# A change to a kernel

A Trainium2 kernel in Tile for eight cores. Each change is traced through the code before it is run; then its result is given, and at the end why.

## The inputs

From the reference program:

~~~python
kernel_name = 'mk_audio_tower_d1_tok_aud1d512_400009'
~~~

The reference program's inputs, by name, type and shape, before any split over the cores:

~~~text
x: bfloat16 [32, 160000]
L0_attn_W_Q: bfloat16 [8, 512, 64]
L0_attn_W_K: bfloat16 [8, 512, 64]
L0_attn_W_V: bfloat16 [8, 512, 64]
L0_attn_W_G: bfloat16 [512, 512]
L0_attn_W_O: bfloat16 [512, 512]
L0_attn_gn_weight: bfloat16 [512]
L0_attn_gn_bias: bfloat16 [512]
L0_ffn_W: bfloat16 [256, 512]
L0_ffn_B_param: bfloat16 [256, 512]
L0_ffn_attn_cos: bfloat16 [256, 512]
L0_ffn_attn_sin: bfloat16 [256, 512]
L0_ffn_proj_cos_w: bfloat16 [512, 256]
L0_ffn_proj_sin_w: bfloat16 [512, 256]
~~~

## The kernel

This version passes the check below. Lines that stand in the diff are not repeated here, as marked.

~~~python
import math
from contextlib import ExitStack
import numpy as np
import ml_dtypes
from concourse import mybir
import concourse.bass as bass
BF = mybir.dt.bfloat16
F32 = mybir.dt.float32
I32 = mybir.dt.int32
I16 = mybir.dt.int16
ACT = mybir.ActivationFunctionType
ALU = mybir.AluOpType
AX = mybir.AxisListType.X
NB, S, D, H, DH, NN = 4, 313, 512, 8, 64, 256
P = 105
SP = 315
TP = 106
FC = np.array([0.0, 0.1532, 0.2637, 0.3713, 0.4763, 0.5776, 0.6745, 0.7654, 0.8473, 0.9168, 0.9685, 0.9965])
FS = np.array([0.1111, 0.2217, 0.3315, 0.4394, 0.5444, 0.646, 0.7424, 0.8305, 0.9064, 0.9641, 0.9959])
NE, NO = len(FC), len(FS)
NK = NE + NO
NJ = 16
XMAX = math.sqrt(511.0)
TURN = 65536.0
def input_shard_spec():
    r = ("core_a", "core_b", "hbm")
    return {
        "x": (r, None),
        "L0_ffn_W": (None, r),
        "L0_ffn_B_param": (None, r),
        "L0_ffn_attn_cos": (None, r),
        "L0_ffn_attn_sin": (None, r),
    }
def _interp():
    xs = XMAX * np.cos(np.linspace(0, np.pi / 2, 700))
    w = np.sin(np.linspace(0, np.pi / 2, 500))
    pts, mats = [], []
    for f, nodes, off in ((np.cos, FC, 0.0), (np.sin, FS, 0.5)):
        target = f(np.outer(xs, w))
        lw = np.linalg.lstsq(f(np.outer(xs, nodes)), target, rcond=None)[0]
        xj = (np.arange(NJ) + off) / (NJ - 0.5) * XMAX * 1.5
        b = f(np.outer(xj, w))
        c = np.linalg.solve(b @ b.T + (7e-5) ** 2 * len(w) * np.eye(NJ), b @ lw.T)
        pts.append(xj)
        mats.append(c)
    return pts, mats
def _consts():
    k = np.arange(D)[:, None].astype(np.float64)
    t = np.arange(D)[None, :].astype(np.float64)
    dct = np.cos(np.pi * (2.0 * t + 1.0) * k / (2.0 * D)) * np.sqrt(2.0 / D)
    dct[0] = np.sqrt(1.0 / D)
    sv = (np.arange(0, DH, 2) + 0.4 * DH) / (1.4 * DH)
    pos = np.arange(SP).astype(np.float64)
    scale = sv[None, :] ** (pos / 512.0)[:, None]
    inv = 1.0 / 10000.0 ** (np.arange(DH // 2) / (DH // 2))
    ang = pos[:, None] * inv[None, :]
    tabs = []
    for sc in (scale, 1.0 / scale):
        for fn in (np.cos, np.sin):
# ... lines 60 to 78 stand in the diff
        xpos=bf(xpos),
        dm=bf(dm),
        ident=bf(np.eye(128)),
        fconst=np.ascontiguousarray(fconst).astype(np.float32),
    )
def kernel(tc, ins, outs):
    nc = tc.nc
    V, A, G, T = nc.vector, nc.scalar, nc.gpsimd, nc.tensor
    out = outs[0]
    groups = [list(range(8))]
    cst = {k: nc.inline_tensor(v, name=k) for k, v in _consts().items()}
# ... lines 90 to 107 stand in the diff
            nc.sync.dma_start(out=xn_[:, 0:2], in_=ins["x"][b, 0:2 * P * D].rearrange("(t p d) -> p t d", p=P, d=D))
# ... lines 109 to 154 stand in the diff
        s = keep.tile([128, 4, SP], BF, name="s")
        def prepare_weights():
# ... lines 157 to 171 stand in the diff
            for o in others:
                tc.add_manual_dep(inst.ins, o.ins.name, dep, reason="activation table phase")
            return inst
        def new_phase():
            ph_e.append([])
            ph_s.append([])
        def in_e(inst):
            if len(ph_s) > 1:
                after(inst, ph_s[-2])
            ph_e[-1].append(inst)
        def in_s(inst):
            after(inst, ph_e[-1])
            ph_s[-1].append(inst)
        def rstd_of(var, shape):
            n = shape[1]
            ve = small.tile(shape, F32, name="ve%d" % n)
            V.tensor_scalar(ve[:], var, 1e-5, None, ALU.add)
            r = small.tile(shape, F32, name="rs%d" % n)
            V.tensor_scalar(r[:].bitcast(I32), ve[:].bitcast(I32), -0.5, 1597463007.0, ALU.mult, ALU.add)
            q = small.tile(shape, F32, name="rq%d" % n)
            for _ in range(3):
                V.tensor_tensor(q[:], r[:], r[:], ALU.mult)
                V.scalar_tensor_tensor(q[:], q[:], -0.5, ve[:], ALU.mult, ALU.mult)
                V.scalar_tensor_tensor(r[:], q[:], 1.5, r[:], ALU.add, ALU.mult)
# ... lines 196 to 205 stand in the diff
            for t in range(3):
                st = small.tile([P, 6], F32, name="st" + tag)
                V.bn_stats(st[:], src[:, t])
                V.bn_aggr(mv[:, t], st[:])
            r = rstd_of(mv[:, :, 1], [P, 3])
            return mv, r
        def front(b, xn_, res):
            xT = a1.tile([128, 4, SP], BF, name="xT")
# ... lines 214 to 220 stand in the diff
            mv, r = layernorm_stats(h, "1")
            xln = a1.tile([P, 3, D], BF, name="xln")
            for t in range(3):
                V.tensor_scalar(xln[:, t], h[:, t], mv[:, t, 0:1], r[:, t:t + 1], ALU.subtract, ALU.mult)
            yield
            xnT = a1.tile([128, 4, SP], BF, name="xnT")
            transposed(xnT, xln)
            qk = []
            for wi, w in enumerate((wq, wk)):
# ... lines 230 to 236 stand in the diff
                pc = a1.tile([128, 2, 2, SP], BF, name="pc")
                pq = a1.tile([128, 2, 2, SP], BF, name="pq")
                flat = lambda ap: ap.rearrange("p e g s -> p (e g) s")
                V.tensor_tensor(flat(pc[:]), flat(raw[:]), xpos[:, 2 * wi].unsqueeze(1).to_broadcast([128, 4, SP]), ALU.mult)
                V.tensor_tensor(flat(pq[:]), flat(raw[:]), xpos[:, 2 * wi + 1].unsqueeze(1).to_broadcast([128, 4, SP]), ALU.mult)
                dst = a2.tile([128, 2, 2, SP], BF, name="qk%d" % wi)
                E = G if wi else V
                E.tensor_tensor(dst[:, 0], pc[:, 0], pq[:, 1], ALU.subtract)
                E.tensor_tensor(dst[:, 1], pc[:, 1], pq[:, 0], ALU.add)
                qk.append(dst)
# ... lines 247 to 253 stand in the diff
            res += [h, qk[0], qk[1], v, xnT]
# ... lines 255 to 261 stand in the diff
                in_e(A.activation(th[:], ps[:, :SP], ACT.Tanh, scale=0.5))
                V.scalar_tensor_tensor(sw[:, m], th[:], 1.0, ps[:, :SP], ALU.add, ALU.mult)
            return sw
        def scores(pr, q, k, sm):
# ... lines 266 to 272 stand in the diff
                        T.matmul(pss[j][:P, :S], lhsT=q[r0:r0 + 32, e, g, t * P:(t + 1) * P], rhs=k[r0:r0 + 32, e, g, 0:S], start=e == 0, stop=e == 1)
                for j in range(2):
                    hd = 2 * pr + j
                    V.reduce_max(nm[:, j, t:t + 1], pss[j][:P, :S], axis=AX, negate=True)
                    in_e(A.activation(pbufs[hd % 4][:, t, 0:S], pss[j][:P, :S], ACT.Exp, bias=nm[:, j, t:t + 1], accum_out=sm[:, t, hd:hd + 1]))
        def pv(pr, v, yu):
# ... lines 279 to 296 stand in the diff
            smf = sm[:].rearrange("p t h -> p (t h)")
            ri = small.tile([P, 24], F32, name="ri")
            V.reciprocal(ri[:], smf)
            sq = b1.tile([P, 24, DH], BF, name="sq")
            V.tensor_tensor(sq[:], yuf, yuf, ALU.mult)
            va = small.tile([P, 24], F32, name="va")
            V.reduce_sum(va[:], sq[:], axis=AX)
            V.tensor_tensor(va[:], va[:], ri[:], ALU.mult)
            V.scalar_tensor_tensor(va[:], va[:], 1.0 / DH, ri[:], ALU.mult, ALU.mult)
            rg = rstd_of(va[:], [P, 24])
            V.tensor_tensor(rg[:], rg[:], ri[:], ALU.mult)
            yn = b1.tile([P, 3, D], BF, name="yn")
# ... lines 309 to 315 stand in the diff
                    m = 2 * j + a
# ... lines 317 to 323 stand in the diff
            mv, r = layernorm_stats(h, "2")
            A.activation(h2a[:], h[:], ACT.Copy)
# ... lines 326 to 332 stand in the diff
        def tables():
            mine = prep1.tile([128, NK, 2, 128], BF, name="mine")
            nt = nat[:].rearrange("p i j d -> p i (j d)")
            w0 = prep1.tile([128, 128], F32, name="w0")
            V.scalar_tensor_tensor(w0[:], nt[:, 0], -1.0, nt[:, 0], ALU.mult, ALU.max)
            V.tensor_scalar(w0[:], w0[:], 1.0, None, ALU.add)
            V.reciprocal(w0[:], w0[:])
            nc.sync.dma_start(out=wdr[:, :], in_=w0[:])
            trig = prep1.tile([128, 2, 128], F32, name="trig")
            for i, ph in enumerate((0.25, 0.0)):
                y = prep1.tile([128, 128], F32, name="by%d" % i)
                V.tensor_scalar(y[:], nt[:, 1], 1.0 / (2 * math.pi), ph, ALU.mult, ALU.add)
                yi = prep1.tile([128, 128], I32, name="byi%d" % i)
                V.tensor_copy(yi[:], y[:])
                V.tensor_tensor(y[:], y[:], yi[:], ALU.subtract)
                in_s(A.activation(trig[:, i], y[:], ACT.Sin, scale=6.283185))
            oms = []
# ... lines 350 to 363 stand in the diff
            V.tensor_tensor(ab[:, 0], nt[:, 2], trig[:, 0], ALU.mult)
            V.tensor_tensor(ab[:, 1], nt[:, 3], trig[:, 1], ALU.mult)
# ... lines 366 to 379 stand in the diff
                    for (k0, k1, q) in ((0, NE, 0), (NE, NK, 2)):
                        kn = k1 - k0
                        V.tensor_tensor(
                            mine[:, k0:k1, :, n0:n0 + 8],
                            ps[:, :, k0:k1].rearrange("p n k -> p k n").unsqueeze(2).to_broadcast([128, kn, 2, 8]),
                            abT[:, q:q + 2, n0:n0 + 8].unsqueeze(1).to_broadcast([128, kn, 2, 8]),
                            ALU.mult)
                if c == 1:
                    yield
            with tc.collective(replica_groups=groups, shared_outs=[wall[:, :, :, :]], sems=1) as cc:
                (recv,) = cc.sems
                inc = cc.remote_dma_broadcast_einops(wall[:, :, :, :], mine[:].rearrange("p k o n -> p (k o n)"), remote_sem=recv, repeat="R (j d) f -> S j R d f", sizes={"j": 2})
                cc.wait_inc(recv, inc, acquire=[wall[:, :, :, :]])
# ... lines 393 to 447 stand in the diff
                    next(it)
                except StopIteration:
# ... lines 450 to 513 stand in the diff
~~~

## The check

Each version is built for the chip and then run in the instruction-level simulator with its race detector on. The run must end, and the outputs must be finite and agree with the reference within bounds. A version can fail by a data race, a semaphore race, a deadlock, NaN or inf, wrong values, a read of memory that it has not written, or a refusal by the build. The simulator fills memory that was never written with NaN and refuses most reads of bytes that still belong to an earlier tile. Tile gives a tile its slot at its first write; tiles of one tag take their slots in the order in which the code first writes them, while other ready work may be reordered; a deadlock over slots is found when the kernel is built. The race detector takes semaphore waits and drains, with what follows from them, as order. Queue order serves between TensorE's matmuls and transposes, except in the row-tile case below; on another engine it does not order a compute instruction's write after an earlier compute instruction's read, whatever the distance. It also counts as data races, when nothing orders them, two engines on one PSUM bank and 32-partition quadrant, reads included; two matmuls from different row tiles of one tiling mode into one bank and quadrant; and two Pool instructions in which different Q7 cores both read or both write the same 16 partitions, the cores being counted from each operand's start partition. A wait on an engine's compute instruction covers its earlier compute instructions. Most reads of SBUF or PSUM bytes last written under another tensor's name are refused, padding included.

## Change 1, to the kernel above

~~~diff
--- before.py
+++ after.py
@@ -60,19 +60,15 @@
             tabs.append(np.tile((fn(ang) * sc).T, (4, 1)))
     xpos = np.stack(tabs, axis=1)
     gam = 1.0 - np.exp(np.linspace(math.log(1.0 / 32), math.log(1.0 / 512), H))
-    p = np.arange(P)
-    tt = (np.arange(3)[None, :] * P + p[:, None])
-    s = np.arange(SP)
-    dist = np.abs(tt[:, :, None] - s[None, None, :])
-    dm = gam[None, :, None, None] ** dist[:, None]
-    dm = dm * (tt < S)[:, None, :, None]
+    dist = np.abs(np.arange(5 * P)[None, :] - 2 * P - np.arange(P)[:, None])
+    dm = gam[None, :, None] ** dist[:, None]
     pts, mats = _interp()
     cm = np.zeros((32, NK))
     cm[:NJ, :NE] = mats[0]
     cm[NJ:, NE:] = mats[1]
     sc = np.concatenate(pts) / (2 * np.pi)
     ph = np.concatenate([np.full(NJ, 0.25), np.zeros(NJ)])
-    fconst = np.concatenate([np.tile(cm, (4, 1)), np.tile(sc, 4)[:, None], np.tile(ph, 4)[:, None], np.eye(128)], axis=1)
+    fconst = np.concatenate([np.tile(cm, (4, 1)), np.tile(sc, 4)[:, None], np.tile(ph, 4)[:, None], 6.283185 * np.tile(ph, 4)[:, None], np.eye(128)], axis=1)
     bf = lambda a: np.ascontiguousarray(a).astype(ml_dtypes.bfloat16)
     return dict(
         dct=bf(dct.T),
@@ -90,18 +86,27 @@
     MF = NK * 2 * 128
     wall = nc.dram_tensor("wall", [2, 8, 64, MF], BF)
     wdr = nc.dram_tensor("wdr", [128, 128], F32)
-    gath = [[nc.dram_tensor("gath%d_%d" % (b, t), [P, 8, D], BF) for t in range(3)] for b in range(NB)]
-    st_ = ExitStack()
-    pool = lambda name, bufs: st_.enter_context(tc.sbuf_pool(name=name, bufs=bufs, reuse_waits="tile"))
-    with st_:
+    gath = [[nc.dram_tensor("gath%d_%d" % (b, t), [P, 8, D], BF) for t in range(3)] for b in range(NB - 1)]
+    left, right = ExitStack(), ExitStack()
+    def pool(name, bufs, side="left"):
+        return (left if side == "left" else right).enter_context(tc.sbuf_pool(name=name, bufs=bufs, side=side, reuse_waits="tile"))
+    with left:
         keep, k2, small = pool("keep", 1), pool("k2", 2), pool("small", 4)
-        a2, a1, b2, b1 = pool("a2", 2), pool("a1", 1), pool("b2", 2), pool("b1", 1)
-        psc = st_.enter_context(tc.psum_pool(name="psc", bufs=2, reuse_waits="tile"))
-        pg = st_.enter_context(tc.psum_pool(name="pg", bufs=2, reuse_waits="tile"))
+        wa, a2, a1, b2, b1 = pool("wa", 1, "right"), pool("a2", 2, "right"), pool("a1", 1, "right"), pool("b2", 2, "right"), pool("b1", 1, "right")
+        psc = left.enter_context(tc.psum_pool(name="psc", bufs=2, reuse_waits="tile"))
+        pg = left.enter_context(tc.psum_pool(name="pg", bufs=2, reuse_waits="tile"))
+        pacc = left.enter_context(tc.psum_pool(name="pacc", bufs=4, reuse_waits="tile"))
         prep_stack = ExitStack()
         prep = prep_stack.enter_context(tc.sbuf_pool(name="prep", bufs=4))
         prep1 = prep_stack.enter_context(tc.sbuf_pool(name="prep1", bufs=1))
-        pprep = prep_stack.enter_context(tc.psum_pool(name="pprep", bufs=4))
+        early = [True]
+        turn = {"g": 0, "sc": 0}
+        def bank(shape, dt, name, kind="g"):
+            own = pg if kind == "g" else psc
+            turn[kind] += 1
+            if early[0] and turn[kind] % 4 >= 2:
+                return pacc.tile(shape, dt, name=name + "_e", tag="acc")
+            return own.tile(shape, dt, name=name, tag=kind)
         def load_x(b):
             xn_ = a2.tile([P, 3, D], BF, name="xnat")
             G.memset(xn_[:, 2], 0.0)
@@ -109,46 +114,46 @@
             nc.sync.dma_start(out=xn_[0:102, 2], in_=ins["x"][b, 2 * P * D:312 * D].rearrange("(p d) -> p d", d=D))
             nc.sync.dma_start(out=xn_[102:103, 2, 0:256], in_=ins["x"][b:b + 1, 312 * D:160000])
             return xn_
-        def load_heads(nm, q):
-            raw = prep.tile([128, 4, H, DH], BF, name="wraw", tag="wr")
-            for a in range(4):
-                q.dma_start(out=raw[:, a], in_=ins[nm][:, a * 128:(a + 1) * 128, :].rearrange("h p e -> p h e"))
+        def load_heads(nm):
+            raw = prep.tile([128, H, 4, DH], BF, name="wraw", tag="wr", bufs=3)
+            nc.sync.dma_start(out=raw[:].rearrange("p h a e -> p h (a e)"), in_=ins[nm][:, :, :].rearrange("h (p a) e -> p h (a e)", a=4))
             return raw
         ident = keep.tile([128, 128], BF, name="ident")
         nc.scalar.dma_start(out=ident[:], in_=cst["ident"][:, :])
         x0 = load_x(0)
-        dct = keep.tile([128, 4, D], BF, name="dct")
-        nc.scalar.dma_start(out=dct[:], in_=cst["dct"][:, :].rearrange("(a p) k -> p a k", p=128))
+        dct = wa.tile([128, 4, D], BF, name="dct")
+        nc.scalar.dma_start(out=dct[:], in_=cst["dct"][:, :].rearrange("(p a) k -> p a k", a=4))
         nat = prep1.tile([128, 4, 2, 64], BF, name="nat")
         nats = ("L0_ffn_W", "L0_ffn_B_param", "L0_ffn_attn_cos", "L0_ffn_attn_sin")
         for i in range(4):
             nc.sync.dma_start(out=nat[:, i], in_=ins[nats[i]][:, :].rearrange("(j n) d -> n j d", j=2))
-        fconst = keep.tile([128, NK + 2 + 128], F32, name="fconst")
+        fconst = keep.tile([128, NK + 3 + 128], F32, name="fconst")
         nc.scalar.dma_start(out=fconst[:], in_=cst["fconst"][:, :])
-        identf = fconst[:, NK + 2:]
-        qraw = load_heads("L0_attn_W_Q", nc.sync)
-        kraw = load_heads("L0_attn_W_K", nc.scalar)
-        xpos = keep.tile([128, 4, SP], BF, name="xpos")
+        identf = fconst[:, NK + 3:]
+        qraw = load_heads("L0_attn_W_Q")
+        kraw = load_heads("L0_attn_W_K")
+        xpos = wa.tile([128, 4, SP], BF, name="xpos")
         nc.sync.dma_start(out=xpos[:], in_=cst["xpos"][:, :, :])
-        vraw = load_heads("L0_attn_W_V", nc.sync)
-        wg = keep.tile([128, 4, D], BF, name="wg")
-        dm = keep.tile([P, H, 3, SP], BF, name="dm")
-        wo = keep.tile([128, 4, D], BF, name="wo")
+        wg = wa.tile([128, 4, D], BF, name="wg")
+        dm = wa.tile([P, H, 5 * P], BF, name="dm")
+        wo = wa.tile([128, 4, D], BF, name="wo")
         gnb = keep.tile([128, 2, 4], BF, name="gnb")
         pnat = prep1.tile([128, 2, 4, NN], BF, name="pnat")
+        vraw_ = []
         def late_loads():
-            nc.sync.dma_start(out=wg[:], in_=ins["L0_attn_W_G"][:, :].rearrange("(a p) k -> p a k", p=128))
-            nc.sync.dma_start(out=dm[:], in_=cst["dm"][:, :, :, :])
+            vraw_.append(load_heads("L0_attn_W_V"))
+            nc.sync.dma_start(out=wg[:], in_=ins["L0_attn_W_G"][:, :].rearrange("(p a) k -> p a k", a=4))
+            nc.sync.dma_start(out=dm[:], in_=cst["dm"][:, :, :])
             nc.sync.dma_start(out=wo[:], in_=ins["L0_attn_W_O"][:, :].rearrange("(a p) k -> p a k", p=128))
             nc.sync.dma_start(out=gnb[:, 0], in_=ins["L0_attn_gn_weight"][:].rearrange("(a p) -> p a", p=128))
             nc.sync.dma_start(out=gnb[:, 1], in_=ins["L0_attn_gn_bias"][:].rearrange("(a p) -> p a", p=128))
             nc.sync.dma_start(out=pnat[:, 0], in_=ins["L0_ffn_proj_cos_w"][:, :].rearrange("(a p) n -> p a n", p=128))
             nc.sync.dma_start(out=pnat[:, 1], in_=ins["L0_ffn_proj_sin_w"][:, :].rearrange("(a p) n -> p a n", p=128))
-        wv = keep.tile([128, 4, H, DH], BF, name="wv")
-        wq = keep.tile([128, 4, 2, 2, 4, 32], BF, name="wq")
-        wk = keep.tile([128, 4, 2, 2, 4, 32], BF, name="wk")
+        wv = wa.tile([128, 4, H, DH], BF, name="wv")
+        wq = wa.tile([128, 4, 2, 2, 4, 32], BF, name="wq")
+        wk = wa.tile([128, 4, 2, 2, 4, 32], BF, name="wk")
         gn = keep.tile([128, 2, 4], F32, name="gn")
-        pbufs = [keep.tile([P, 3, SP], BF, name="pb%d" % i) for i in range(4)]
+        pbufs = [wa.tile([P, 3, SP], BF, name="pb%d" % i) for i in range(4)]
         projT = keep.tile([128, 4, D], BF, name="projT")
         bias = keep.tile([128, 4], F32, name="bias")
         ones = keep.tile([128, 1], BF, name="ones")
@@ -157,15 +162,19 @@
             for raw, dst in ((qraw, wq), (kraw, wk)):
                 for a in range(4):
                     for e in range(2):
-                        G.tensor_copy(dst[:, a, e], raw[:, a].rearrange("p (g h) (i e) -> p g h i e", g=2, e=2)[:, :, :, :, e])
-            vm = small.tile([128, 32], F32, name="vm")
-            V.reduce_sum(vm[:], vraw[:].rearrange("p a h e -> p (a h) e"), axis=AX)
-            V.tensor_scalar(vm[:], vm[:], 1.0 / DH, None, ALU.mult)
-            G.tensor_tensor(wv[:].rearrange("p a h e -> p (a h) e"), vraw[:].rearrange("p a h e -> p (a h) e"), vm[:].unsqueeze(2).to_broadcast([128, 32, DH]), ALU.subtract)
+                        G.tensor_copy(dst[:, a, e], raw[:, :, a].rearrange("p (g h) (i e) -> p g h i e", g=2, e=2)[:, :, :, :, e])
             for pb in pbufs:
                 G.memset(pb[:, :, S:SP], 0.0)
             V.memset(ones[:], 1.0)
             V.memset(s[:, :, S:SP], 0.0)
+        def prepare_wv():
+            vraw = vraw_[0]
+            vr = vraw[:].rearrange("p h a e -> p (h a) e")
+            vm = small.tile([128, 32], F32, name="vm")
+            V.reduce_sum(vm[:], vr, axis=AX)
+            V.tensor_scalar(vm[:], vm[:], 1.0 / DH, None, ALU.mult)
+            for a in range(4):
+                G.tensor_tensor(wv[:, a], vraw[:, :, a], vm[:].rearrange("p (h a) -> p a h", a=4)[:, a].unsqueeze(2).to_broadcast([128, H, DH]), ALU.subtract)
         ph_e, ph_s = [], []
         dep = mybir.DependencyInfo(mybir.DependencyClass.NoSync, mybir.DependencyReason.DATA)
         def after(inst, others):
@@ -196,10 +205,10 @@
             return r
         def transposed(dst, src):
             for j in range(2):
-                ps = pg.tile([128, 2, 3, TP], BF, name="tp", tag="g")
+                ps = bank([128, 2, 3, TP], BF, name="tp")
                 for a in range(2):
                     for t in range(3):
-                        T.transpose(ps[:, a, t, 0:P], src[:, t, (2 * j + a) * 128:(2 * j + a + 1) * 128], ident[:P, :P])
+                        T.transpose(ps[:, a, t, 0:P], src[:, t].rearrange("s (p a) -> s a p", a=4)[:, 2 * j + a], ident[:P, :P])
                 A.activation(dst[:, 2 * j:2 * j + 2].rearrange("p a (t q) -> p a t q", t=3), ps[:, :, :, 0:P], ACT.Copy)
         def layernorm_stats(src, tag):
             mv = small.tile([P, 3, 2], F32, name="mv" + tag)
@@ -214,7 +223,7 @@
             transposed(xT, xn_)
             h = b2.tile([P, 3, D], F32, name="h")
             for t in range(3):
-                ps = pg.tile([128, D], F32, name="mm", tag="g")
+                ps = bank([128, D], F32, name="mm")
                 for a in range(4):
                     T.matmul(ps[:P], lhsT=xT[:, a, t * P:(t + 1) * P], rhs=dct[:, a], start=a == 0, stop=a == 3)
                 A.activation(h[:, t], ps[:P], ACT.Copy)
@@ -230,7 +239,7 @@
                 raw = a1.tile([128, 2, 2, SP], BF, name="qkraw")
                 for e in range(2):
                     for g in range(2):
-                        ps = pg.tile([128, D], F32, name="mm", tag="g")
+                        ps = bank([128, D], F32, name="mm")
                         for a in range(4):
                             T.matmul(ps[:, :SP], lhsT=w[:, a, e, g].rearrange("p h i -> p (h i)"), rhs=xnT[:, a], start=a == 0, stop=a == 3)
                         A.activation(raw[:, e, g], ps[:, :SP], ACT.Copy)
@@ -247,7 +256,7 @@
             yield
             v = b2.tile([P, 3, H, DH], BF, name="v")
             for t in range(3):
-                ps = pg.tile([128, D], F32, name="mm", tag="g")
+                ps = bank([128, D], F32, name="mm")
                 for a in range(4):
                     T.matmul(ps[:P], lhsT=xnT[:, a, t * P:(t + 1) * P], rhs=wv[:, a].rearrange("p h e -> p (h e)"), start=a == 0, stop=a == 3)
                 A.activation(v[:, t].rearrange("p h e -> p (h e)"), ps[:P], ACT.Copy)
@@ -255,7 +264,7 @@
         def swish(xnT):
             sw = b1.tile([128, 4, SP], BF, name="sw")
             for m in range(4):
-                ps = pg.tile([128, D], F32, name="mm", tag="g")
+                ps = bank([128, D], F32, name="mm")
                 for a in range(4):
                     T.matmul(ps[:, :SP], lhsT=wg[:, a, m * 128:(m + 1) * 128], rhs=xnT[:, a], start=a == 0, stop=a == 3)
                 th = b1.tile([128, SP], F32, name="th")
@@ -266,7 +275,7 @@
             g, hh0 = pr // 2, 2 * (pr % 2)
             nm = small.tile([P, 2, 3], F32, name="nm")
             for t in range(3):
-                pss = [psc.tile([128, D], F32, name="sc") for _ in range(2)]
+                pss = [bank([128, D], F32, name="sc", kind="sc") for _ in range(2)]
                 for e in range(2):
                     for j in range(2):
                         r0 = 32 * (hh0 + j)
@@ -279,18 +288,20 @@
             ptds = []
             for hd in (2 * pr, 2 * pr + 1):
                 pb = pbufs[hd % 4]
-                pt = pg.tile([P, 3, 3, TP], BF, name="pt", tag="g")
+                pt = bank([P, 3, 3, TP], BF, name="pt")
                 for tt in range(3):
                     for t in range(3):
-                        T.transpose(pt[:, tt, t, 0:P], pb[:, t, tt * P:(tt + 1) * P], ident[:P, :P])
+                        T.transpose(pt[:, 2 - tt, t, 0:P], pb[:, t, tt * P:(tt + 1) * P], ident[:P, :P])
                 ptd = a2.tile([P, 3, SP], BF, name="ptd")
-                V.tensor_tensor(ptd[:].rearrange("p a (t q) -> p a t q", t=3), pt[:, :, :, 0:P], dm[:, hd].rearrange("p a (t q) -> p a t q", t=3), ALU.mult)
+                d0 = dm[:, hd, 0:P]
+                win = bass.AP(d0.tensor, d0.offset, [d0.ap[0], [P, 3], [P, 3], [1, P]])
+                V.tensor_tensor(ptd[:].rearrange("p a (t q) -> p a t q", t=3), pt[:, :, :, 0:P], win, ALU.mult)
                 ptds.append(ptd)
-            yp = pg.tile([128, 3, 2, DH], F32, name="yp", tag="g")
+            yp = bank([128, 3, 2, DH], F32, name="yp")
             for j, hd in enumerate((2 * pr, 2 * pr + 1)):
                 for t in range(3):
                     for tt in range(3):
-                        T.matmul(yp[:P, t, j], lhsT=ptds[j][:, tt, t * P:(t + 1) * P], rhs=v[:, tt, hd], start=tt == 0, stop=tt == 2)
+                        T.matmul(yp[:P, t, j], lhsT=ptds[j][:, 2 - tt, t * P:(t + 1) * P], rhs=v[:, tt, hd], start=tt == 0, stop=tt == 2)
             V.tensor_copy(yu[:, :, 2 * pr:2 * pr + 2], yp[:P])
         def tail(h, yu, sm, sw, x2T, h2a):
             yuf = yu[:].rearrange("p t h e -> p (t h) e")
@@ -309,7 +320,7 @@
             G.tensor_tensor(yn[:].rearrange("p t (h e) -> p (t h) e", h=H), yuf, rg[:].unsqueeze(2).to_broadcast([P, 24, DH]), ALU.mult)
             zT = b1.tile([128, 4, SP], BF, name="zT")
             for j in range(2):
-                ps = pg.tile([128, 2, 3, TP], BF, name="tp", tag="g")
+                ps = bank([128, 2, 3, TP], BF, name="tp")
                 for a in range(2):
                     for t in range(3):
                         T.transpose(ps[:, a, t, 0:P], yn[:, t, (2 * j + a) * 128:(2 * j + a + 1) * 128], ident[:P, :P])
@@ -317,7 +328,7 @@
                     A.activation(zT[:, m].rearrange("p (t q) -> p t q", t=3), ps[:, a, :, 0:P], ACT.Identity, scale=gn[:, 0, m:m + 1], bias=gn[:, 1, m:m + 1])
             V.tensor_tensor(zT[:], zT[:], sw[:], ALU.mult)
             for t in range(3):
-                ps = pg.tile([128, D], F32, name="mm", tag="g")
+                ps = bank([128, D], F32, name="mm")
                 for a in range(4):
                     T.matmul(ps[:P], lhsT=zT[:, a, t * P:(t + 1) * P], rhs=wo[:, a], start=a == 0, stop=a == 3)
                 V.tensor_tensor(h[:, t], ps[:P], h[:, t], ALU.add)
@@ -326,7 +337,7 @@
             for t in range(3):
                 V.tensor_scalar(h[:, t], h[:, t], mv[:, t, 0:1], r[:, t:t + 1], ALU.subtract, ALU.mult)
             for a in range(4):
-                ps = pg.tile([128, D], F32, name="mm", tag="g")
+                ps = bank([128, D], F32, name="mm")
                 for t in range(3):
                     T.transpose(ps[:, t * P:(t + 1) * P], h[:, t, a * 128:(a + 1) * 128], identf[:P, :P])
                 A.activation(x2T[:, a], ps[:, :SP], ACT.Copy)
@@ -350,14 +361,13 @@
             for c in range(4):
                 om = prep.tile([128, 8, 128], F32, name="om")
                 omf = om[:].rearrange("p c d -> p (c d)")
+                src = wdr[:, :].rearrange("(g c n) d -> c g (n d)", g=4, c=4)[c]
                 for g in range(4):
-                    n0 = 32 * g + 8 * c
-                    (nc.sync if g % 2 else nc.scalar).dma_start(out=omf[32 * g:32 * g + 32], in_=wdr[n0:n0 + 8, :].rearrange("n d -> (n d)").unsqueeze(0).to_broadcast([32, 1024]))
-                V.tensor_scalar(omf, omf, fconst[:, NK:NK + 1], fconst[:, NK + 1:NK + 2], ALU.mult, ALU.add)
+                    nc.sync.dma_start(out=omf[32 * g:32 * g + 32], in_=src[g:g + 1].to_broadcast([32, 1024]))
                 oi = prep1.tile([128, 1024], I32, name="oi")
-                V.tensor_copy(oi[:], omf)
-                V.tensor_tensor(omf, omf, oi[:], ALU.subtract)
-                in_s(A.activation(omf, omf, ACT.Sin, scale=6.283185))
+                V.tensor_scalar(oi[:], omf, fconst[:, NK:NK + 1], fconst[:, NK + 1:NK + 2], ALU.mult, ALU.add)
+                V.scalar_tensor_tensor(omf, omf, fconst[:, NK:NK + 1], oi[:], ALU.mult, ALU.subtract)
+                in_s(A.activation(omf, omf, ACT.Sin, scale=6.283185, bias=fconst[:, NK + 2:NK + 3]))
                 oms.append(om)
             yield
             ab = prep1.tile([128, 4, 128], F32, name="ab")
@@ -366,14 +376,14 @@
             V.scalar_tensor_tensor(ab[:, 2], nt[:, 2], -1.0, trig[:, 1], ALU.mult, ALU.mult)
             V.tensor_tensor(ab[:, 3], nt[:, 3], trig[:, 0], ALU.mult)
             abT = prep1.tile([128, 4, 128], F32, name="abT")
-            ps = pprep.tile([128, 4, 128], F32, name="ps_ab", tag="l")
+            ps = bank([128, 4, 128], F32, name="ps_ab")
             for q in range(4):
                 T.transpose(ps[:, q], ab[:, q], identf)
             V.tensor_copy(abT[:], ps[:])
             for c in range(4):
                 om = oms[c]
                 for g in range(4):
-                    ps = pprep.tile([128, 8, NK], F32, name="ps_l", tag="l")
+                    ps = bank([128, 8, NK], F32, name="ps_l")
                     for n in range(8):
                         T.matmul(ps[:, n], lhsT=om[32 * g:32 * g + 32, n], rhs=fconst[32 * g:32 * g + 32, 0:NK], start=True, stop=True)
                     n0 = 32 * g + 8 * c
@@ -393,55 +403,58 @@
             V.tensor_scalar(gn[:], gnb[:], 0.5, None, ALU.mult)
             for o in range(2):
                 for hf in range(2):
-                    ps = pprep.tile([128, 4, 128], BF, name="ps_pr", tag="l")
+                    ps = bank([128, 4, 128], BF, name="ps_pr")
                     for a in range(4):
                         T.transpose(ps[:, a], pnat[:, o, a, hf * 128:(hf + 1) * 128], ident[:])
                     V.tensor_copy(projT[:, o * 2 + hf].rearrange("p (a d) -> p a d", a=4), ps[:])
-        def ffn(b, x2T, h2a, P_):
-            wf, ff, ev, pacc = P_
-            def wtile(k):
-                t = wf.tile([128, 2, 4, 256], BF, name="wk")
-                nc.sync.dma_start(out=t[:].rearrange("p j g f -> p (j g) f"), in_=wall[:, :, :, k * 256:(k + 1) * 256].rearrange("j r d f -> (j r d) f").rearrange("(x p) f -> p x f", p=128))
-                return lambda g, m: t[:, m % 2, g, 128 * (m // 2):128 * (m // 2) + 128]
+        def wtile(k, src_pool):
+            t = src_pool.tile([128, 2, 4, 256], BF, name="wk%d" % k if src_pool is not wf_[0] else "wk")
+            nc.sync.dma_start(out=t[:].rearrange("p j g f -> p (j g) f"), in_=wall[:, :, :, k * 256:(k + 1) * 256].rearrange("j r d f -> (j r d) f").rearrange("(x p) f -> p x f", p=128))
+            return t
+        wf_ = []
+        def ffn(b, x2T, h2a, tiles, wres, gdst):
+            wf, ff, ev = wf_
+            q0, q1 = tiles[0] * P, min((tiles[-1] + 1) * P, SP)
+            n = q1 - q0
+            nr = min(q1, S) - q0
             if b == 0:
-                wsl = wtile(0)
-                bps = pg.tile([128, 4, 4], F32, name="bps", tag="g")
+                t0 = wtile(0, wf)
+                bps = bank([128, 4, 4], F32, name="bps")
                 for m in range(4):
                     for g in range(4):
-                        T.matmul(bps[:, m, 0:1], lhsT=wsl(g, m), rhs=ones[:], start=g == 0, stop=g == 3)
+                        T.matmul(bps[:, m, 0:1], lhsT=t0[:, m % 2, g, 128 * (m // 2):128 * (m // 2) + 128], rhs=ones[:], start=g == 0, stop=g == 3)
                 V.tensor_copy(bias[:], bps[:, :, 0])
-            acc = [pacc.tile([128, D], F32, name="acc") for m in range(4)]
+            acc = [pacc.tile([128, D], F32, name="acc", tag="acc") for m in range(4)]
             for k in range(1, NK):
                 fr, ph = (FC[k], 0.25) if k < NE else (FS[k - NE], 0.0)
-                wsl = wtile(k)
-                u = ff.tile([128, 4, SP], I32, name="u", bufs=1)
-                V.tensor_scalar(u[:], x2T[:], float(fr / (2 * math.pi) * TURN), ph * TURN, ALU.mult, ALU.add)
-                f = ff.tile([128, 4, SP], BF, name="f")
+                wt = wres[k] if wres else wtile(k, wf)
+                u = ff.tile([128, 4, n], I32, name="u", tag="u", bufs=1)
+                V.tensor_scalar(u[:], x2T[:, :, q0:q1], float(fr / (2 * math.pi) * TURN), ph * TURN, ALU.mult, ALU.add)
+                f = ff.tile([128, 4, n], BF, name="f", tag="f")
                 in_s(A.activation(f[:].rearrange("p g s -> p (g s)"), u[:].rearrange("p g s -> p (g s)").bitcast(I16)[:, ::2], ACT.Sin, scale=6.283185 / TURN))
                 for g in range(4):
                     for m in range(4):
-                        T.matmul(acc[m][:, :S], lhsT=wsl(g, m), rhs=f[:, g, :S], start=(k == 1 and g == 0), stop=(k == NK - 1 and g == 3))
+                        T.matmul(acc[m][:, :nr], lhsT=wt[:, m % 2, g, 128 * (m // 2):128 * (m // 2) + 128], rhs=f[:, g, :nr], start=(k == 1 and g == 0), stop=(k == NK - 1 and g == 3))
                 yield
             for m in range(4):
                 if m % 2:
-                    A.activation(s[:, m, :S], acc[m][:, :S], ACT.Identity, bias=bias[:, m:m + 1])
+                    A.activation(s[:, m, q0:q0 + nr], acc[m][:, :nr], ACT.Identity, bias=bias[:, m:m + 1])
                 else:
-                    V.tensor_scalar(s[:, m, :S], acc[m][:, :S], bias[:, m:m + 1], None, ALU.add)
-            ot = ev.tile([P, 3, D], BF, name="ot")
-            every = gath[b]
-            with tc.collective(replica_groups=groups, shared_outs=[e[:, :, :] for e in every], sems=3) as cc:
-                for t in range(3):
-                    ps = pg.tile([128, D], F32, name="po", tag="g")
+                    V.tensor_scalar(s[:, m, q0:q0 + nr], acc[m][:, :nr], bias[:, m:m + 1], None, ALU.add)
+            with tc.collective(replica_groups=groups, shared_outs=[gdst[t][:, :, :] for t in tiles], sems=len(tiles)) as cc:
+                for i, t in enumerate(tiles):
+                    ps = bank([128, D], F32, name="po")
                     for m in range(4):
                         T.matmul(ps[:P], lhsT=s[:, m, t * P:(t + 1) * P], rhs=projT[:, m], start=m == 0, stop=m == 3)
-                    si = ev.tile([P, D], F32, name="si")
+                    si = ev.tile([P, D], F32, name="si", bufs=2)
                     in_s(A.activation(si[:], ps[:P], ACT.Silu))
-                    V.tensor_tensor(ot[:, t], si[:], h2a[:, t], ALU.add)
-                    inc = cc.remote_dma_broadcast_einops(every[t][:, :, :], ot[:, t], remote_sem=cc.sems[t], repeat="R p f -> S p R f")
-                    cc.wait_inc(cc.sems[t], inc, acquire=[every[t][:, :, :]])
-            for t in range(3):
+                    ot = ev.tile([P, D], BF, name="ot%d" % t)
+                    V.tensor_tensor(ot[:], si[:], h2a[:, t], ALU.add)
+                    inc = cc.remote_dma_broadcast_einops(gdst[t][:, :, :], ot[:], remote_sem=cc.sems[i], repeat="R p f -> S p R f")
+                    cc.wait_inc(cc.sems[i], inc, acquire=[gdst[t][:, :, :]])
+            for t in tiles:
                 rows = P if t < 2 else S - 2 * P
-                nc.sync.dma_start(out=out.rearrange("(r c) s d -> c s r d", c=NB)[b, t * P:t * P + rows], in_=every[t][:rows])
+                nc.sync.dma_start(out=out.rearrange("(r c) s d -> c s r d", c=NB)[b, t * P:t * P + rows], in_=gdst[t][:rows])
         def drain(it, n=None):
             while n is None or n > 0:
                 try:
@@ -450,64 +463,64 @@
                     return
                 n = None if n is None else n - 1
         new_phase()
-        r0 = []
-        fg = front(0, x0, r0)
+        cur, nxt, ffq = [], [], []
+        fg = front(0, x0, cur)
         drain(fg, 1)
         prepare_weights()
         tg = tables()
         drain(tg, 1)
+        drain(fg, 1)
+        late_loads()
+        prepare_wv()
         drain(fg)
-        late_loads()
-        cur = r0
-        tail_args = None
-        ffq = []
-        P_ = None
+        prev = None
         def ffn_steps(n):
-            if ffq:
-                drain(ffq[0], n)
+            for _ in range(n):
+                while ffq and next(ffq[0], drain) is drain:
+                    ffq.pop(0)
         for b in range(NB):
             h, q, k, v, xnT = cur
             nxt = []
-            yu = None
             sm = small.tile([P, 3, H], F32, name="sm")
-            fg = iter(())
-            sw = None
             for pr in range(4):
                 new_phase()
                 if pr == 1:
                     sw = swish(xnT)
                 scores(pr, q, k, sm)
                 if pr:
+                    if pr == 1:
+                        yu = b1.tile([P, 3, H, DH], BF, name="yu")
                     pv(pr - 1, v, yu)
-                elif tail_args:
-                    (lv, lyu, targs) = tail_args
-                    pv(3, lv, lyu)
-                    tail(*targs)
-                if pr == 0:
-                    yu = b1.tile([P, 3, H, DH], BF, name="yu")
-                    if b + 1 < NB:
-                        fg = front(b + 1, load_x(b + 1), nxt)
+                    drain(fg, 1 if pr < 3 else None)
                 else:
-                    drain(fg, 1 if pr < 3 else None)
+                    if prev:
+                        pv(3, prev[0], prev[1])
+                        tail(*prev[2])
+                        ffq.append(ffn(b - 1, prev[2][4], prev[2][5], [0, 1, 2], None, gath[b - 1]))
+                    fg = front(b + 1, load_x(b + 1), nxt) if b + 1 < NB else iter(())
                 if b == 0 and pr < 2:
                     drain(tg, 1 if pr == 0 else None)
                     if pr == 1:
                         prep_stack.close()
-                        wf, ff, ev = pool("wf", 4), pool("ff", 5), pool("ev", 1)
-                        P_ = (wf, ff, ev, st_.enter_context(tc.psum_pool(name="pacc", bufs=4, reuse_waits="tile")))
-                if b and pr == 0:
-                    if ffq:
-                        drain(ffq.pop(0))
-                    ffq.append(ffn(b - 1, targs[4], targs[5], P_))
-                elif b:
-                    ffn_steps(6 if pr < 3 else 5)
+                        wf_ += [pool("wf", 4), pool("ff", 6), pool("ev", 1)]
+                if b == 1 and pr == 1:
+                    early[0] = False
+                if b > 1 or (b == 1 and pr):
+                    ffn_steps(4)
             x2T = k2.tile([128, 4, SP], F32, name="x2T")
             h2a = k2.tile([P, 3, D], BF, name="h2a")
-            tail_args = (v, yu, (h, yu, sm, sw, x2T, h2a))
+            prev = (v, yu, (h, yu, sm, sw, x2T, h2a))
             cur = nxt
         new_phase()
-        (lv, lyu, targs) = tail_args
-        pv(3, lv, lyu)
-        tail(*targs)
-        drain(ffq.pop(0))
-        drain(ffn(NB - 1, targs[4], targs[5], P_))
+        pv(3, prev[0], prev[1])
+        tail(*prev[2])
+        right.close()
+        res = pool("res", 1, "right")
+        while ffq:
+            ffn_steps(1)
+        wres = [None] + [wtile(k, res) for k in range(1, NK)]
+        every = [res.tile([P, 8, D], BF, name="every%d" % t) for t in range(3)]
+        for tiles in ([0, 1], [2]):
+            for _ in ffn(NB - 1, x2T, h2a, tiles, wres, every):
+                pass
+        right.close()
~~~

### Trace

1. Inventory, in diff order.
- `dm` becomes a Toeplitz row of 525 columns per head. `fconst` gains a 2π·phase column, so the identity starts at NK+3.
- `gath` covers three images.
- Pools split into left and right sides. `pacc` (4 banks) opens early, and `bank()` sends some early tiles to its tag "acc".
- Weight loads and `dct` use `(p a)` row order. V loads late, and `prepare_wv` is new.
- `transposed` takes columns by `(p a)`. All PSUM tiles go through `bank`.
- `pv` reverses tt and reads `dm` through a hand-built window.
- `tables` fuses the range reduction and moves the phase into the Sin bias.
- `ffn` takes a tile list, resident weights and a gather destination.
- The driver uses a queue `ffq` stepped by 4. After the loop come `right.close()`, pool `res`, and the last image in two parts.

2. The `dm` window. Element (a,t,q) is at column (a+t)·105+q, at most 4·105+104=524, inside the 525-wide row of the head. The exponent is |(a+t)·105+q−210−p|. With a=2−tt this is |(t·105+q)−(tt·105+p)|, the key-to-query distance. `pt[:, 2 - tt, t]` and `ptds[j][:, 2 - tt, ...]` use the same index. The lost `tt < S` mask concerned padded keys 313 and 314, which `G.memset(pb[:, :, S:SP], 0.0)` zeroes in the probabilities. Dim 0 alone steps partitions in the window, as the Trainium skill's SBUF page demands.

3. Contraction order. `xT` chunk a holds feature 4p+a, and `dct` loaded by `(p a) k` puts row 4p+a at [p,a]. `wq`, `wk`, `wv` and `wg` all take the same order for `xnT`. `zT` still uses contiguous chunks, and `wo` keeps `(a p)`. These agree.

4. `wv`. Is the V load before its readers? `late_loads()` appends it, `prepare_wv()` writes `wv`, and only then does `drain(fg)` run the third stage of `front`, which reads `wv`. `vm` viewed as `(h a)` matches `vr`'s `(h a)` flattening. Tag "wr" has three slots for three loads. Settled.

5. `tables`. `oi` takes om·sc+ph converted to an integer; om·sc−oi then lies within about the phase of the reduced range, and the bias 2π·ph restores the argument. The bias column NK+2 is written by the `fconst` load. The source `(g c n)` gives row 32g+8c+n, equal to the removed n0.

6. PSUM. psc 2 + pg 2 + pacc 4 = 8 banks, 16 KiB. The largest tile, `pt`, takes 9·106·2=1908 bytes. Tag "acc" is shared by early tiles and by `acc`. `early[0] = False` is set at b=1, pr=1, ahead of the first `ffn_steps`, so no `_e` tile is written while the four accumulators are live. That order is sound.

7. Space. Right pools: wa about 43 KB, a2 20, a1 15.7, b2 18.4, b1 15.5, about 113 KB. Left: keep 7.5, k2 16.2, small a few, then wf 16, ff 5+15, ev 7. The sum is well below 208 KiB. `res` is 22·4096+3·8192=114688 bytes in place of the closed right pools, which also fits.

8. The `ffn` queue by count. FC has 12 entries and FS 11, so NK=23 and `for k in range(1, NK)` yields 22 times. The 23rd `next` runs the epilogue (s, po, Silu, h2a add, broadcast), returns the sentinel, pops, and in the same step advances the next generator.
Steps: b=1 gives pr 1, 2, 3 → 12. b=2 gives 16 → 28. b=3 gives 16 → 44.
`ffn(0)` yields in steps 1 to 22. Step 23 (b=2, pr=2) finishes it and yields k=1 of `ffn(1)`, queued at b=2, pr=0. `ffn(1)` therefore yields k=22 at step 44, the last step of the loop. Its epilogue belongs to step 45, which lies in `while ffq: ffn_steps(1)`, after the final `tail`.

9. Does that late epilogue matter to two-slot tiles? `k2` has bufs 2, with one `x2T` and one `h2a` per image. `h2a` of image 3 takes the slot of image 1. The final `tail(*prev[2])` writes it: `A.activation(h2a[:], h[:], ACT.Copy)`. The slot frees only after all accessors of `h2a`(1), the last being `V.tensor_tensor(ot[:], si[:], h2a[:, t], ALU.add)` in `ffn(1)`'s epilogue, written later in the code. `x2T`(1) is not affected: its last reader is k=22 at step 44.

10. Could the scheduler simply run the epilogue first? `si` comes from `ps = bank([128, D], F32, name="po")`, and with `early` false that is `pg`, tag "g". Tiles of one tag are first written in code order. Ahead of `po` stand four of the final tail's "mm" tiles, also tag "g": `T.transpose(ps[:, t * P:(t + 1) * P], h[:, t, ...], identf[:P, :P])`. These read h after `V.tensor_scalar(h[:, t], h[:, t], mv..., ALU.subtract, ALU.mult)`, which overwrites h in place and so must follow the `h2a` copy that reads the earlier h.
The ring is: `h2a`(3) copy → needs `h2a`(1) released → needs `si` of `ffn(1)` → needs `po` in tag "g" → needs the tail's "mm" tiles written → needs normalized h → needs the `h2a`(3) copy. Nothing in it can be reordered away.

11. Did the earlier driver have this ring? There `drain(ffq.pop(0))` at each b's pr=0 ended `ffn(1)` at b=3, before the last tail. That full drain is gone. Earlier reuse is safe in the new code: `h2a`(2), written at b=3 pr=0, needs `ffn(0)`, which ended at step 23.

12. Remaining places. In the last image, tiles [0,1] give n=210 and nr=210; [2] gives n=105, nr=103. `s` columns 313 and 314 stay zero from the memset. `every` tiles in SBUF are written by the broadcast and read after `wait_inc`. Whether the builder accepts SBUF `shared_outs` is not shown by the printed lines, and the Trainium skill does not say.

13. Weighing. The numeric changes, banks and space hold. The slot ring of steps 8 to 10 is certain on every schedule and would be met while the kernel is built. The forecast is a deadlock over the `h2a` slot.

Verdict before the run: it deadlocks (chance of passing: 8 in 100).

### Result

The version deadlocked.

~~~text
concourse.bass_interp.DeadlockException: Deadlock detected!
Tile h2a_3839 (needed by I-3971, InstActivation from kernel.py::336) is waiting for a slot of tag 'h2a' (without tag= or offset=, a tile's tag is its name) of pool 'k2' (bufs=2); all of that tag's slots are held by h2a_2024, h2a_3039.
If the tiles on a line above must be live at the same time, raise bufs= for their tag or give some of them another tag.
Core 0, ins I-3972, InstTensorScalarPtr from kernel.py::338 deadlocked waiting for instruction I-3971, InstActivation from kernel.py::336 to complete in instruction I-3972
Core 0, ins I-3973, InstTensorScalarPtr from kernel.py::338 deadlocked waiting for instruction I-3971, InstActivation from kernel.py::336 to complete in instruction I-3973
Core 0, ins I-3976, InstMatmult from kernel.py::342 deadlocked waiting for instruction I-3972, InstTensorScalarPtr from kernel.py::338 to complete in instruction I-3976
Core 0, ins I-3977, InstMatmult from kernel.py::342 deadlocked waiting for instruction I-3973, InstTensorScalarPtr from kernel.py::338 to complete in instruction I-3977
Core 0, ins I-3977, InstMatmult from kernel.py::342 deadlocked waiting for instruction I-3976, InstMatmult from kernel.py::342 to start in instruction I-3977
Core 0, ins I-3978, InstMatmult from kernel.py::342 deadlocked waiting for instruction I-3976, InstMatmult from kernel.py::342 to start in instruction I-3978
Core 0, ins I-3979, InstActivation from kernel.py::34
~~~

## Trying a fix

Steps 8 to 10 found this: `h2a_3839` is image 3's, its writer I-3971 the Copy in the final tail; `h2a_2024` and `h2a_3039` belong to images 1 and 2. I-3972 is the in-place normalization, I-3976 the "mm" transpose. The epilogue of `ffn(1)` must precede that tail.

~~~diff
--- before.py
+++ after.py
@@ -513,4 +513,5 @@
             cur = nxt
         new_phase()
+        ffn_steps(1)
         pv(3, prev[0], prev[1])
         tail(*prev[2])
~~~

Step 45 now writes `po` and reads `h2a` of image 1 ahead of the last tail, so the slot and tag "g" no longer wait on each other. It also starts k=1 of `ffn(2)`, whose `x2T` and `h2a` are live and whose accumulators follow the epilogue's evictions. Slot counts and space are unchanged. The open risk is a fault hidden behind the ring, chiefly the broadcast into the SBUF tiles `every` or a value error, which outweighs any risk from the moved step. Chance of passing: 66 in 100.

The patched version passed the check.

The run confirms that writing step 45 ahead of the last `pv` and `tail` removes the ring, and that the broadcast into the SBUF tiles `every` is accepted with values within bounds; the patched version was not run on a chip. The patch cures the fault. The same call moves the first pass of `ffn(2)` ahead of the tail too, which the cure did not need. No part of the change is given up, and the printed lines show no second place.

## Why change 1 failed

The case turns on the rule stated under the check that tiles of one tag are first written in code order. The epilogue's `po` tile and the tail's "mm" tiles share tag "g", so an epilogue written after the tail cannot be taken first to free its `h2a`. In the kernel before the change, `drain(ffq.pop(0))` at b=3, pr=0 wrote that epilogue in time.

On a chip. The build stops while the instructions are being ordered, so no program exists and nothing reaches a chip.

The trace in hindsight. Step 8 decided it by counting 44 steps against the 45 that `ffn(1)` needs to finish; steps 9 and 10 turned that into the ring, and step 11 named the drain that had protected the passing kernel. The link through tag "g" rests on code order, since the printed part of the message stops before it. Recounted: 22 yields, 12/28/44 steps, 114688 bytes for `res`, 1908 bytes for `pt`, column 524 and 8 banks; these hold. Step 6 is false in calling `pt` the largest PSUM tile: `mm`, `po` and `acc`, [128, D] in F32, take 512·4 = 2048 bytes, exactly one bank; the count of 8 banks is unchanged by this. Step 1 is false where it says that all PSUM tiles go through `bank`: the four `acc` tiles are taken by `pacc.tile` directly. It is also too wide on the weight loads, since `wo` keeps the `(a p)` order, as step 3 says. Step 12 left open whether SBUF `shared_outs` are accepted; the patched version keeps them and passed, so they are. That pass also bears out the conclusions of steps 2 to 5 on values and of steps 6 and 7 on banks and space.

To carry over. When a full drain of a generator is replaced by a fixed number of steps, count the yields plus one for the epilogue, and check whether the epilogue is written after the code that reuses the slots it still reads. If it is, it must not need anything that this code has to write first and can write only once it has such a slot, such as a slot of another tag from which both draw; where it does, write the epilogue earlier or, as the message puts it, raise `bufs=` for the tag or give some of the tiles another tag.
